# A change to a kernel

A Trainium2 kernel in raw Bass. Each change is traced through the code before it is run; then its result is given, and at the end why.

## The inputs

From the reference program:

~~~python
kernel_name = 'mk_cond_seq_d4_seqx_r2_28f49e'
~~~

The reference program's inputs, by name, type and shape:

~~~text
x: float32 [8, 512, 512]
cond_2048: float32 [8, 1024]
cond_1024: float32 [8, 512]
mask_BxS_ik0: int32 [8, 512]
mask_BxSx1_fk1: float32 [8, 512, 1]
mask_BxS_ff1: float32 [8, 512]
L0_cond_norm_scale: float32 [512]
L0_cond_norm_bias: float32 [512]
L0_cond_Wq: float32 [512, 512]
L0_cond_bq: float32 [512]
L0_cond_Wk: float32 [512, 512]
L0_cond_bk: float32 [512]
L0_cond_Wv: float32 [512, 512]
L0_cond_bv: float32 [512]
L0_cond_film_emb_W: float32 [1024, 1024]
L0_cond_film_emb_b: float32 [1024]
L0_cond_film_norm_scale: float32 [512]
L0_cond_film_norm_bias: float32 [512]
L0_cond_film_out_W: float32 [512, 512]
L0_cond_film_out_b: float32 [512]
L1_cond_ln_w: float32 [512]
L1_cond_ln_b: float32 [512]
L1_cond_Wq: float32 [512, 512]
L1_cond_bq: float32 [512]
L1_cond_Wk: float32 [512, 512]
L1_cond_bk: float32 [512]
L1_cond_Wv: float32 [512, 512]
L1_cond_bv: float32 [512]
L1_cond_W_emb: float32 [1024, 1024]
L1_cond_b_emb: float32 [1024]
L1_cond_ln2_w: float32 [512]
L1_cond_ln2_b: float32 [512]
L1_cond_W_out: float32 [512, 512]
L1_cond_b_out: float32 [512]
L2_cond_norm_w: float32 [512]
L2_cond_norm_b: float32 [512]
L2_cond_q_w: float32 [512, 512]
L2_cond_q_b: float32 [512]
L2_cond_k_w: float32 [512, 512]
L2_cond_k_b: float32 [512]
L2_cond_v_w: float32 [512, 512]
L2_cond_v_b: float32 [512]
L2_cond_emb_w: float32 [1024, 1024]
L2_cond_emb_b: float32 [1024]
L2_cond_sb_norm_w: float32 [512]
L2_cond_sb_norm_b: float32 [512]
L2_cond_out_w: float32 [512, 512]
L2_cond_out_b: float32 [512]
L3_cond_norm1_g: float32 [512]
L3_cond_norm1_b: float32 [512]
L3_cond_norm2_g: float32 [512]
L3_cond_norm2_b: float32 [512]
L3_cond_Wx: float32 [1024, 512]
L3_cond_bx: float32 [1024]
L3_cond_Wz: float32 [1024, 512]
L3_cond_bz: float32 [1024]
L3_cond_Wf: float32 [512, 1024]
L3_cond_bf: float32 [512]
L3_cond_Wada: float32 [1536, 1024]
L3_cond_bada: float32 [1536]
L3_cond_Wc1: float32 [1024, 1024]
L3_cond_bc1: float32 [1024]
L3_cond_Wc2: float32 [1024, 1024]
L3_cond_bc2: float32 [1024]
L3_cond_Wdbc1: float32 [96, 1024]
L3_cond_Wdt1: float32 [1024, 64]
L3_cond_bdt1: float32 [1024]
L3_cond_Alog1: float32 [1024, 16]
L3_cond_Dp1: float32 [1024]
L3_cond_Wdbc2: float32 [96, 1024]
L3_cond_Wdt2: float32 [1024, 64]
L3_cond_bdt2: float32 [1024]
L3_cond_Alog2: float32 [1024, 16]
L3_cond_Dp2: float32 [1024]
~~~

## The kernel

This version passes the check below. Parts that the changes do not touch are left out, as marked.

~~~python
import concourse.bass as bass
from concourse import mybir
from contextlib import ExitStack
F32 = mybir.dt.float32
I32 = mybir.dt.int32
ALU = mybir.AluOpType
ACT = mybir.ActivationFunctionType
AX = mybir.AxisListType
P = 128
B = 8
T = 512
D = 512
E = 1024
N = 16
R = 64
TT = T // P
DT = D // P
ET = E // P
EPS = 1e-5
NEG = -1.0e30
SP_CAP = 40.0
NW, NB, BQ, BK, FS, FH, N2W, N2B = range(8)
# ... lines 23 to 29 stand in the diff
        for engine in set(self.by):
            self.per[engine] = self.by.count(engine)
        self.n = len(self.by)
    def full(self, b, name, k=0):
        return (b + 1) * self.n + self.first[name] + k + 1
    def drained(self, b, name, k=0):
        at = self.first[name] + k
        engine = self.by[at]
        return engine, (b + 1) * self.per[engine] + self.by[: at + 1].count(engine)
    def before(self, b, name, k, ring):
        at = self.first[name] + k - ring
        if at >= 0:
            engine = self.by[at]
# ... lines 43 to 48 stand in the diff
    def take(self, name):
        self.held.append(self.nc.alloc_semaphore(name=name))
# ... lines 51 to 55 left out
def prologue(nc, sems, d, mod_all, banks):
    with ExitStack() as ctx:
        sb = lambda n, s, t=F32: ctx.enter_context(nc.sbuf_tensor("pro_" + n, s, t))
# ... lines 59 to 73 left out
        full, drained, mod_step, ada_ready = sem("full"), sem("drained"), sem("mod_step"), sem("ada_ready")
# ... lines 75 to 77 left out
        with nc.Block() as block:
# ... lines 79 to 151 left out
            def _(dve):
# ... lines 153 to 187 left out
                for s in range(2):
                    for m in range(8):
# ... lines 190 to 193 left out
                        dve.tensor_copy(fused[i % 2][:, :], banks[3 + i % 2][:, :]).then_inc(fused_ready, 1)
                dve.wait_ge(fused_full, 18)
                dve.tensor_tensor(mod_all["bzc"][:, :], banks[5][:, 0:16], mod_all["ssm_cols"][:, BC:BC + 16], ALU.add)
def attention_layer(nc, sems, d, mod_all, banks, layer, x_in, x_out):
    H = (16, 8, 16)[layer]
# ... lines 199 to 209 stand in the diff
    HG = 4
    NG = H // HG
    UNITS = TT * H
    with ExitStack() as ctx:
        sb = lambda n, s, t=F32: ctx.enter_context(nc.sbuf_tensor(pre + n, s, t))
# ... lines 215 to 217 left out
        rows = sb("rows", [P, 3, D])
# ... lines 219 to 221 left out
        keep_in = sb("keep_in", [P, B * TT], I32 if layer == 0 else F32)
        keep = sb("keep", [P, B * TT])
# ... lines 224 to 235 stand in the diff
        y_stats = sb("y_stats", [P, TT, 6])
        y_mv = sb("y_mv", [P, TT, 2])
        y_rstd = sb("y_rstd", [P, TT])
        k_max = sb("k_max", [P, DT])
        k_sum = sb("k_sum", [P, DT])
        q_max = sb("q_max", [P, TT, H])
        q_sum = sb("q_sum", [P, TT, H])
# ... lines 243 to 253 stand in the diff
        x_loaded = [sem(f"x_loaded{j}") for j in range(2)]
        mask_loaded = [sem(f"mask_loaded{j}") for j in range(2)]
        x_stored = [sem(f"x_stored{j}") for j in range(2)]
        psum_full = sem("psum_full")
        drained = {"act": sem("act_drained"), "dve": sem("dve_drained")}
        mask_ready, stats_ready, mv_ready = sem("mask_ready"), sem("stats_ready"), sem("mv_ready")
        var_ready, rstd_ready, xn_ready, xb_ready = sem("var_ready"), sem("rstd_ready"), sem("xn_ready"), sem("xb_ready")
        k_max_ready, k_exp_ready, rk_ready = sem("k_max_ready"), sem("k_exp_ready"), sem("rk_ready")
        k_norm_ready = sem("k_norm_ready")
        q_max_ready, q_sub_ready, q_exp_ready = sem("q_max_ready"), sem("q_sub_ready"), sem("q_exp_ready")
        q_sum_ready, v_ready, out_ready = sem("q_sum_ready"), sem("v_ready"), sem("out_ready")
# ... lines 265 to 267 left out
        pt_full, pt_ready, pv_done, y_drained = sem("pt_full"), sem("pt_ready"), sem("pv_done"), sem("y_drained")
        def wait_bank(pe, b, name, k):
# ... lines 270 to 288 stand in the diff
        def transposes(pe, b, name, src):
            for k in range(4):
                wait_bank(pe, b, name, k)
                for i in range(4):
                    last = pe.transpose(bank_of(name, k)[:, i * P:(i + 1) * P], src[:, i, k * P:(k + 1) * P],
                                        ident[:, :])
                last.then_inc(psum_full, 1)
        def project_t(pe, b, name, weight):
            for m in range(DT):
                wait_bank(pe, b, name, m)
                for k in range(DT):
                    last = pe.matmul(bank_of(name, m)[:, :], weight[:, k, m * P:(m + 1) * P], xn_t[:, k, :],
                                     start=(k == 0), stop=(k == DT - 1))
                last.then_inc(psum_full, 1)
        def project(pe, b, name, src_t, weight):
            for t in range(TT):
                wait_bank(pe, b, name, t)
                for k in range(DT):
                    last = pe.matmul(bank_of(name, t)[:, :], src_t[:, k, t * P:(t + 1) * P], weight[:, k, :],
                                     start=(k == 0), stop=(k == DT - 1))
                last.then_inc(psum_full, 1)
        def attention_pe(pe, b):
            pe.wait_ge(*wait_drained(b, "Q", DT - 1))
            def scores(g):
                quad, t = g // TT, g % TT
                for i in range(HG):
                    if g > 0:
                        pe.wait_ge(s_drained, b * UNITS + g * HG + i - HG + 1)
                    head = slice(dh * i, dh * (i + 1))
# ... lines 318 to 399 left out
        with nc.Block() as block:
            @block.sync
            def _(sp):
# ... lines 403 to 408 left out
                sp.dma_start(rows[:, :, :].rearrange("p r n -> p (r n)"),
                             d["att_rows"][layer:layer + 1, :].broadcast_to([P, 3 * D])).then_inc(w_loaded, 16)
                sp.dma_start(ident[:, :], d["ident"]).then_inc(w_loaded, 16)
                sp.dma_start(block_mask[:, :], d["block_masks"][:, 1 if dh == 64 else 0, :]).then_inc(w_loaded, 16)
                sp.dma_start(keep_in[:, :], d[f"mask{layer}_t"]).then_inc(w_loaded, 16)
                def load(b, j):
# ... lines 415 to 449 stand in the diff
            def _(pool):
# ... lines 451 to 521 stand in the diff
                            wait_bank(pe, b, "A", g)
# ... lines 523 to 553 stand in the diff
                    dve.tensor_scalar(keep[:, :], keep_in[:, :], 1.0, None, ALU.not_equal).then_inc(const_ready, 1)
# ... lines 555 to 557 left out
                col = lambda v, k: cols[:, v * DT + k:v * DT + k + 1]
                def norm_stats(b, src, out, agg, stats_sem, agg_sem):
                    for t in range(TT):
                        dve.bn_stats(out[:, t, :], src[:, t, :]).then_inc(stats_sem, 1)
                    for t in range(TT):
# ... lines 563 to 569 stand in the diff
                                          ).then_inc(mask_ready, 1)
# ... lines 571 to 603 stand in the diff
                        dve.wait_ge(rk_ready, b + 1)
# ... lines 605 to 608 left out
                    for t in range(TT):
                        dve.wait_ge(psum_full, st.full(b, "V", t))
                        dve.tensor_tensor(v_tm[:, t, :], bank_of("V", t)[:, :], rows[:, 1, :], ALU.add
                                          ).then_inc(drained["dve"], 1)
                        dve.wait_ge(*wait_drained(b, "V", t))
                        dve.tensor_scalar(v_tm[:, t, :], v_tm[:, t, :], keep[:, bass.ds(b * TT + t, 1)], None, ALU.mult
                                          ).then_inc(v_ready, 1)
# ... lines 616 to 623 stand in the diff
                            dve.wait_ge(psum_full, st.full(b, "A", g))
                            if layer == 0:
                                ins = dve.tensor_tensor(attn[:, g, :], bank_of("A", g)[:, 0:P], block_mask[:, :],
                                                        ALU.mult)
                            else:
                                ins = dve.scalar_tensor_tensor(attn[:, g, :], bank_of("A", g)[:, 0:P],
                                                               k_sum[:, g:g + 1], block_mask[:, :], ALU.mult, ALU.mult)
                            ins.then_inc(drained["dve"], 1)
                        dve.wait_ge(q_sum_ready, 2 * b + 2)
                        for t in range(TT):
                            dve.wait_ge(psum_full, st.full(b, "Y", t))
                            dve.tensor_tensor(y[:, t, :].rearrange("p (h e) -> p h e", e=dh),
                                              bank_of("Y", t)[:, :].rearrange("p (h e) -> p h e", e=dh),
                                              q_sum[:, t, :].unsqueeze(2).broadcast_to([P, H, dh]), ALU.mult
# ... lines 638 to 656 stand in the diff
    plan = []
    for p in range(PARTS):
        plan += [(f"Z1{p}", 2, "act"), (f"O{p}", 1, "dve")]
# ... lines 660 to 662 left out
    st = Stages(plan)
    RING = 2
    def bank_of(name, k):
        return banks[6 if name[:2] == "Z1" else 7 if name[0] == "O" else 6 + (st.first[name] + k) % RING]
    GE = 4
    UNITS = 4
    STEPS = UNITS * N
# ... lines 670 to 673 left out
    with ExitStack() as ctx:
        sb = lambda n, s, t=F32: ctx.enter_context(nc.sbuf_tensor("ssm_" + n, s, t))
# ... lines 676 to 689 left out
        skip, xs, xn = work[:, 0], work[:, 1], work[:, 2]
        x = sb("x", [P, TT, D])
        xn_t = sb("xn_t", [P, DT, T])
# ... lines 693 to 709 left out
        w_loaded, const_ready, passed = sem("w_loaded"), sem("const_ready"), sem("passed")
        half_ready, w_out_loaded = sem("half_ready"), sem("w_out_loaded")
        x_loaded, x_stored, ada_loaded, gate_loaded = sem("x_loaded"), sem("x_stored"), sem("ada_loaded"), sem("gate_loaded")
        resid_stored, resid_loaded = sem("resid_stored"), sem("resid_loaded")
        ring_loaded = [sem(f"ring_loaded{i}") for i in range(2)]
        full = sem("full")
        drained = {"act": sem("act_drained"), "dve": sem("dve_drained")}
        stats_ready, mv_ready, var_ready, rstd_ready = sem("stats_ready"), sem("mv_ready"), sem("var_ready"), sem("rstd_ready")
        stats2_ready, mv2_ready, var2_ready, rstd2_ready = sem("stats2_ready"), sem("mv2_ready"), sem("var2_ready"), sem("rstd2_ready")
        xn_ready, xs_ready, xn2_ready, resid_ready = sem("xn_ready"), sem("xs_ready"), sem("xn2_ready"), sem("resid_ready")
# ... lines 720 to 724 left out
        silu_ready, gated, out_ready = sem("silu_ready"), sem("gated"), sem("out_ready")
        def wait_drained(b, name, k):
            engine, count = st.drained(b, name, k)
            return drained[engine], count
        def ring_count(b, name, i):
            return (b * 12 + (BUILT[name] * 4 + 4) + i + 1) * 16
        def batches(eng, before, body, after):
            before()
            body(0, True, False)
            with eng.Fori(1, B - 1) as b:
# ... lines 735 to 755 stand in the diff
                sp.dma_start(ident[:, :], d["ident"]).then_inc(w_loaded, 16)
# ... lines 757 to 759 left out
                sp.dma_start(bf_row[:, :], d["bf_row"].broadcast_to([P, D])).then_inc(w_loaded, 16)
# ... lines 761 to 836 left out
                def norms(b):
                    rsqrt(b, mv, rstd, mv_ready, var_ready, rstd_ready)
                    rsqrt(b, mv2, rstd2, mv2_ready, var2_ready, rstd2_ready)
                    rows = lambda row: row.unsqueeze(1).broadcast_to([P, TT, D])
                    pool.tensor_tensor(skip, xs, rows(bf_row[:, :]), ALU.add).then_inc(resid_ready, 1)
                    pool.wait_ge(resid_ready, b * 3 + 1)
                    pool.tensor_tensor(skip, skip, rows(ada[:, 2, :]), ALU.mult).then_inc(resid_ready, 1)
                    pool.wait_ge(resid_ready, b * 3 + 2)
                    pool.wait_ge(xn_ready, (b + 1) * TT)
                    pool.tensor_tensor(x[:, :, :], skip, x[:, :, :], ALU.add).then_inc(resid_ready, 1)
# ... lines 847 to 864 left out
                def body(b, first, last):
                    pool.wait_ge(resid_ready, (b + 1) * 3)
                    pool.wait_ge(full, st.full(b - 1, "T", DT - 1))
                    direction(b, 0)
                    if not last:
                        pool.wait_ge(x_loaded, (b + 2) * 16)
                        norms(b + 1)
                        pool.wait_ge(resid_ready, (b + 2) * 3)
                        pool.wait_ge(full, st.full(b, "T", DT - 1))
                    direction(b, 1)
# ... lines 875 to 878 left out
            def _(act):
# ... lines 880 to 885 left out
                def drain(b, name, k, out, func, bank=None, **kw):
                    act.wait_ge(full, st.full(b, name, k))
                    act.activation(out, bank_of(name, k if bank is None else bank)[:, :], func, **kw
                                   ).then_inc(drained["act"], 1)
# ... lines 890 to 898 left out
                    out = tile({"Z0": z[0], "Z1": z[1], "MX": mx}[name])
# ... lines 900 to 908 left out
                def norms(b):
                    for k in range(DT):
                        drain(b, "T", k, xn_t[:, k, :], ACT.Identity, scale=cols[:, G2 + k:G2 + k + 1],
                              bias=cols[:, B2 + k:B2 + k + 1])
# ... lines 913 to 946 left out
                def deltas(b, sums):
                    sums()
                    if not isinstance(b, int) or b >= 0:
                        act.wait_ge(gated, (b + 1) * ET)
                    act.wait_ge(*wait_drained(b, "Z0", ET - 1))
                    softplus((b + 1) * 2, direct=True)
                def before():
                    for j in range(2):
                        load_ring("Z0", j, j)
                    around_front(act, drained["act"], "act", lambda: norms(-1),
                                 lambda: [drain_tile(-1, "Z0", m, m % 2, "Z1") for m in range(ET)], deltas)
                def body(b, first, last):
                    act.wait_ge(dbu_ready, SPARE + b * STEPS)
                    unit(b, 0, 0, "Z1", "MX")
                    act.wait_ge(full, st.full(b, "Y00", 0))
                    unit(b, 0, 1, "MX", None if last else "Z0")
                    act.wait_ge(*wait_drained(b, "MX", ET - 1))
                    for m in range(ET):
# ... lines 965 to 977 stand in the diff
                        deltas(b, lambda: None)
                act.preload_act_table_set("natural_log_exp_and_others")
                batches(act, before, body, lambda: None)
            @block.tensor
            def _(pe):
                pe.sem_inc(turned, 1)
# ... lines 984 to 993 left out
                def norms(b):
                    pe.wait_ge(xn2_ready, (b + 2) * TT)
                    for k in range(DT):
                        wait_bank(b, "T", k)
                        for t in range(TT):
                            last = pe.transpose(bank_of("T", k)[:, t * P:(t + 1) * P], xn[:, t, k * P:(k + 1) * P], ident[:, :])
                        last.then_inc(full, 1)
# ... lines 1001 to 1024 left out
                def unit(b, s, g, name, first=False):
# ... lines 1026 to 1041 left out
                    if name == "Z1":
                        pe.wait_ge(*wait_drained(b - 1, "DL0", ET - 1))
                        for p in range(PARTS):
                            for j in range(2):
                                if 2 * p + j > 0:
                                    pe.wait_ge(*wait_drained(b, f"Z1{p if j else p - 1}", 1 - j))
# ... lines 1048 to 1054 stand in the diff
                            wait_bank(b, name, k)
                        pe.sem_inc(passed, 1)
                        base = st.drained(b, name, 0)[1]
# ... lines 1058 to 1075 left out
                        tile(-1, "Z0", m // 2, m % 2)
                def deltas(b, sums):
                    pe.wait_ge(*wait_drained(b, "Z0", ET - 1))
                    dbc(b, 0)
                    sums()
                    dbc_turned(b, 0)
                    dl(b, 0)
# ... lines 1083 to 1085 left out
                def body(b, first, last):
                    unit(b, 0, 0, "Z1", first)
                    sums(b, 0, 0)
                    unit(b, 0, 1, "MX")
                    pe.wait_ge(*wait_drained(b, f"Z1{PARTS - 1}", 1))
                    dbc(b, 1)
# ... lines 1092 to 1098 stand in the diff
                    dl(b, 1)
                    if not last:
                        pe.wait_ge(*wait_drained(b, "T", DT - 1))
                        pe.sem_inc(passed, 1)
                    unit(b, 1, 0, None)
                    sums(b, 1, 0)
# ... lines 1105 to 1120 stand in the diff
                batches(pe, before, body, after)
            @block.vector
            def _(dve):
                dve.sem_inc(added, TT)
                dve.sem_inc(scanned, SCANNED)
# ... lines 1126 to 1200 left out
                def unit(b, s, g, first=False):
# ... lines 1202 to 1226 left out
                    if (s, g) == (0, 0):
                        for n in range(2, N, 2):
                            scan(base + n, 0)
                            add(base + n - 1, n - 1)
                            scan(base + n + 1, 1)
# ... lines 1232 to 1238 stand in the diff
                            n = pair * 2
                            scan(base + n, 0)
                            add(base + n - 1, n - 1)
                            scan(base + n + 1, 1)
                            add(base + n, n)
                    add(base + N - 1, N - 1)
# ... lines 1245 to 1251 stand in the diff
                        dve.tensor_tensor(y_sum[:, g * GE + e, :], bank_of(f"Y{s}{g}", e)[:, :],
                                          y_sum[:, g * GE + e, :], ALU.add).then_inc(drained["dve"], 1)
                def gating(b, g):
                    dve.wait_ge(*wait_drained(b, f"Y1{g}", GE - 1))
                    for m in range(g * GE, (g + 1) * GE):
                        dve.wait_ge(silu_ready, b * ET + m + 1)
                        dve.tensor_tensor(mx[:, m, :], y_sum[:, m, :], mx[:, m, :], ALU.mult).then_inc(gated, 1)
                def deltas(b, sums):
                    dbc(b, 0, None if isinstance(b, int) and b < 0 else b * 32 + 32)
                    sums()
                    dbc_turned(b, 0)
                    softplus(b, 0, (b + 1) * 2)
                    dve.wait_ge(*wait_drained(b, "TC0", 0))
# ... lines 1265 to 1269 left out
                def body(b, first, last):
# ... lines 1271 to 1289 left out
                    unit(b, 1, 0)
                    sums(b, 1, 0)
# ... lines 1292 to 1300 stand in the diff
                    for t in range(TT):
                        output(B, t)
                batches(dve, before, body, after)
def program(nc, d, out):
    with ExitStack() as ctx:
        banks = [ctx.enter_context(nc.psum_tensor(f"bank{i}", [P, 512], F32)) for i in range(8)]
        sb = lambda n, s: ctx.enter_context(nc.sbuf_tensor(n, s, F32))
# ... lines 1308 to 1336 left out
    col = lambda a: a.reshape(-1, P).T
# ... lines 1338 to 1386 left out
~~~

## The check

Each version is built for the chip and then run in the instruction-level simulator with its race detector on. The run must end, and the outputs must be finite and agree with the reference within bounds. A version can fail by a data race, a semaphore race, a deadlock, NaN or inf, wrong values, a read of memory that it has not written, or a refusal by the build. The simulator fills memory that was never written with NaN and refuses most reads of bytes that still belong to an earlier tile.

## Change 1, to the kernel above

~~~diff
--- before.py
+++ after.py
@@ -23,7 +23,7 @@
 G2, B2, BX, BC, BZ, BDT, DPC = 0, 4, 8, 16, 32, 40, 56
 class Stages:
     def __init__(self, plan):
-        self.first, self.by, self.per = {}, [], {}
+        self.plan, self.first, self.by, self.per = plan, {}, [], {}
         for name, n, engine in plan:
             self.first[name] = len(self.by)
             self.by += [engine] * n
@@ -43,6 +43,16 @@
             return engine, (b + 1) * self.per[engine] + self.by[: at + 1].count(engine)
         engine = self.by[at + self.n]
         return engine, b * self.per[engine] + self.by[: at + self.n + 1].count(engine)
+def absent(stages, eng, semaphore, by, b, first, n=1):
+    plan = stages.plan
+    at = [i[0] for i in plan].index(first)
+    count = lambda part: sum(k for _, k, engine in part if by in ("pe", engine))
+    if not count(plan[at:at + n]):
+        return
+    before = (b + 1) * count(plan) + count(plan[:at])
+    if not isinstance(before, int) or before > 0:
+        eng.wait_ge(semaphore, before)
+    eng.sem_inc(semaphore, count(plan[at:at + n]))
 class LayerSemaphores:
     def __init__(self, nc):
         self.nc, self.held = nc, []
@@ -199,11 +209,11 @@
     dh = D // H
     linear = layer < 2
     if linear:
-        plan = [("T", 4, "act"), ("K", 4, "dve"), ("Q", 4, "dve"), ("V", 4, "dve"), ("TK", 4, "act"),
-                ("A", 4, "dve"), ("TQ", 4, "act"), ("Y", 4, "dve"), ("TY", 4, "act"), ("O", 4, "dve")]
+        plan = [("V", 4, "dve"), ("TK", 4, "act"), ("TQ", 4, "act"), ("A", 4, "dve"), ("Y", 4, "dve"),
+                ("T", 4, "act"), ("K", 4, "dve"), ("TY", 4, "act"), ("Q", 4, "dve"), ("O", 4, "dve")]
     else:
-        plan = [("T", 4, "act"), ("K", 4, "act"), ("Q", 4, "act"), ("V", 4, "dve"),
-                ("YT", 4, "dve"), ("TY", 4, "act"), ("O", 4, "dve")]
+        plan = [("V", 4, "dve"), ("YT", 4, "dve"), ("T", 4, "act"), ("K", 4, "act"),
+                ("TY", 4, "act"), ("Q", 4, "act"), ("O", 4, "dve")]
     st = Stages(plan)
     bank_of = lambda name, k: banks[(st.first[name] + k) % 8]
     pre = f"l{layer}_"
@@ -224,12 +234,12 @@
         mask_in = [sb(f"mask_in{j}", [P, T], I32 if layer == 0 else F32) for j in range(2)]
         mask_add = sb("mask_add", [P, T])
         x = [sb(f"x{j}", [P, TT, D]) for j in range(2)]
+        out = [sb(f"out{j}", [P, TT, D]) for j in range(2)]
         xn = sb("xn", [P, TT, D])
         xn_t = sb("xn_t", [P, DT, T])
         k_t = sb("k_t", [P, DT, T])
         v_tm = sb("v_tm", [P, TT, D])
         q_t = sb("q_t", [P, DT, T])
-        attn = sb("attn", [P, DT, P])
         stats = sb("stats", [P, TT, 6])
         mv = sb("mv", [P, TT, 2])
         rstd = sb("rstd", [P, TT])
@@ -243,11 +253,12 @@
         if linear:
             k_tm, q_tm, y = (sb(n, [P, TT, D]) for n in ("k_tm", "q_tm", "y"))
             h_t = sb("h_t", [P, DT, T])
+            attn = sb("attn", [P, DT, P])
         else:
             prob = sb("prob", [P, 2 * HG, T])
             prob_t = sb("prob_t", [P, 2, HG, TT, T])
             y_t = sb("y_t", [P, DT, T])
-            y, h_t = xn, xn_t
+            y, h_t = prob[:, 0:TT, :], prob[:, TT:2 * TT, :]
             s_max = sb("s_max", [P, TT * H])
         w_loaded, const_ready, passed = sem("w_loaded"), sem("const_ready"), sem("passed")
         half_ready = sem("half_ready")
@@ -270,19 +281,16 @@
             if linear:
                 engine, count = st.before(b, name, k, 8)
                 pe.wait_ge(drained[engine], count)
-            elif name == "T":
-                engine, count = st.drained(b - 1, "O", k)
-                pe.wait_ge(drained[engine], count)
-            elif name == "K":
-                engine, count = st.drained(b - 1, "TY", k)
-                pe.wait_ge(drained[engine], count)
-            elif name in ("Q", "V", "O"):
-                engine, count = st.drained(b, {"Q": "T", "V": "K", "O": "YT"}[name], k)
-                pe.wait_ge(drained[engine], count)
+            elif name in ("K", "TY", "Q", "O"):
+                pe.wait_ge(*wait_drained(b, {"K": "YT", "TY": "T", "Q": "K", "O": "TY"}[name], k))
+            elif name == "V":
+                pe.wait_ge(*wait_drained(b - 1, "O", k))
         def batches(eng, body):
-            with eng.Fori(0, B // 2) as pair:
+            with eng.Fori(0, B // 2 - 1) as pair:
                 for j in range(2):
-                    body(pair * 2 + j, pair, j)
+                    body(pair * 2 + j, pair, j, False)
+            body(B - 2, B // 2 - 1, 0, False)
+            body(B - 1, B // 2 - 1, 1, True)
         def wait_drained(b, name, k):
             engine, count = st.drained(b, name, k)
             return drained[engine], count
@@ -415,35 +423,23 @@
                     sp.dma_start(x[j][:, :, :], x_in[b].rearrange("(t p) n -> p t n", p=P)).then_inc(x_loaded[j], 16)
                     sp.dma_start(mask_in[j][:, :], d[f"mask{layer}"][b].broadcast_to([P, T])).then_inc(mask_loaded[j], 16)
                 load(0, 0)
+                load(1, 1)
+                def body(b, pair, j, more):
+                    if more:
+                        sp.wait_ge(xb_ready, b + 1)
+                        sp.sem_inc(passed, 1)
+                        sp.wait_ge(mask_ready, b + 2)
+                        sp.sem_inc(passed, 1)
+                        load(b + 2, j)
+                    sp.wait_ge(out_ready, (b + 1) * TT)
+                    sp.sem_inc(passed, 1)
+                    sp.dma_start(x_out[b].rearrange("(t p) n -> p t n", p=P), out[j][:, :, :]
+                                 ).then_inc(x_stored[j], 16)
                 with sp.Fori(0, B // 2 - 1) as pair:
                     for j in range(2):
-                        b = pair * 2 + j
-                        if j == 0:
-                            sp.wait_ge(x_stored[1], pair * 16 + 16)
-                            sp.sem_inc(passed, 1)
-                            sp.wait_ge(mask_ready, b + 1)
-                            sp.sem_inc(passed, 1)
-                            load(b + 1, 1)
-                        sp.wait_ge(out_ready, (b + 1) * TT)
-                        sp.sem_inc(passed, 1)
-                        sp.dma_start(x_out[b].rearrange("(t p) n -> p t n", p=P), x[j][:, :, :]
-                                     ).then_inc(x_stored[j], 16)
-                        if j == 0:
-                            sp.wait_ge(x_stored[0], pair * 16 + 32)
-                            sp.sem_inc(passed, 1)
-                            sp.wait_ge(mask_ready, b + 2)
-                            sp.sem_inc(passed, 1)
-                            load(b + 2, 0)
-                b = B - 2
-                sp.wait_ge(x_stored[1], B // 2 * 16)
-                sp.wait_ge(mask_ready, b + 1)
-                sp.sem_inc(passed, 1)
-                load(b + 1, 1)
+                        body(pair * 2 + j, pair, j, True)
                 for j in range(2):
-                    sp.wait_ge(out_ready, (b + j + 1) * TT)
-                    sp.sem_inc(passed, 1)
-                    sp.dma_start(x_out[b + j].rearrange("(t p) n -> p t n", p=P), x[j][:, :, :]
-                                 ).then_inc(x_stored[j], 16)
+                    body(B - 2 + j, B // 2 - 1, j, False)
                 for j in range(2):
                     sp.wait_ge(x_stored[j], B // 2 * 16 + 16)
             @block.gpsimd
@@ -451,71 +447,108 @@
                 pool.memset(minus_half[:, :], -0.5).then_inc(half_ready, 1)
                 pool.wait_ge(half_ready, 1)
                 pool.wait_ge(w_loaded, 9 * 16)
-                def body(b, pair, j):
+                def norms(b, pair, j):
                     pool.wait_ge(mv_ready, (b + 1) * TT)
                     pool.sem_inc(passed, 1)
                     pool.tensor_scalar(rstd[:, :], mv[:, :, 1], EPS, 0.0, ALU.add, ALU.add).then_inc(var_ready, 1)
                     pool.wait_ge(var_ready, b + 1)
                     pool.tensor_tensor(rstd[:, :], rstd[:, :], minus_half[:, :], ALU.pow).then_inc(rstd_ready, 1)
+                    pool.wait_ge(x_stored[j], pair * 16 + 16)
+                    pool.sem_inc(passed, 1)
                     pool.wait_ge(xn_ready, (b + 1) * TT)
-                    pool.tensor_tensor(x[j][:, :, :], x[j][:, :, :],
+                    pool.tensor_tensor(out[j][:, :, :], x[j][:, :, :],
                                        rows[:, 2, :].unsqueeze(1).broadcast_to([P, TT, D]), ALU.add
                                        ).then_inc(xb_ready, 1)
+                def body(b, pair, j, last):
+                    if not last:
+                        norms(b + 1, pair + j, 1 - j)
                     pool.wait_ge(y_mv_ready, (b + 1) * TT)
                     pool.sem_inc(passed, 1)
                     pool.tensor_scalar(y_rstd[:, :], y_mv[:, :, 1], EPS, 0.0, ALU.add, ALU.add).then_inc(y_var_ready, 1)
                     pool.wait_ge(y_var_ready, b + 1)
                     pool.tensor_tensor(y_rstd[:, :], y_rstd[:, :], minus_half[:, :], ALU.pow).then_inc(y_rstd_ready, 1)
+                norms(0, 0, 0)
                 batches(pool, body)
             @block.scalar
             def _(act):
-                act.sem_inc(drained["act"], st.per["act"])
                 act.wait_ge(w_loaded, 9 * 16)
                 col = lambda v, k: cols[:, v * DT + k:v * DT + k + 1]
                 def drain(b, name, k, out, func, **kw):
                     act.wait_ge(psum_full, st.full(b, name, k))
                     act.activation(out, bank_of(name, k)[:, :], func, **kw).then_inc(drained["act"], 1)
-                def body(b, pair, j):
+                def next_norms(b):
                     for k in range(DT):
                         drain(b, "T", k, xn_t[:, k, :], ACT.Identity, scale=col(NW, k), bias=col(NB, k))
+                def next_k(b):
+                    for k in range(DT):
+                        drain(b, "K", k, k_t[:, k, :], ACT.Identity, bias=col(BK, k))
+                def next_q(b):
+                    for k in range(DT):
+                        drain(b, "Q", k, q_t[:, k, :], ACT.Identity, bias=col(BQ, k))
+                def next_exps(b):
+                    act.wait_ge(k_max_ready, 2 * (b + 2))
+                    for k in range(DT):
+                        act.activation(k_t[:, k, :], k_t[:, k, :], ACT.Exp, bias=k_max[:, k:k + 1],
+                                       accum_out=k_sum[:, k:k + 1]).then_inc(k_exp_ready, 1)
+                    for t in range(TT):
+                        act.wait_ge(q_sub_ready, (b + 1) * TT + t + 1)
+                        act.activation(q_tm[:, t, :], q_tm[:, t, :], ACT.Exp).then_inc(q_exp_ready, 1)
+                def body(b, pair, j, last):
                     if linear:
-                        act.wait_ge(k_max_ready, 2 * (b + 1))
-                        for k in range(DT):
-                            act.activation(k_t[:, k, :], k_t[:, k, :], ACT.Exp, bias=k_max[:, k:k + 1],
-                                           accum_out=k_sum[:, k:k + 1]).then_inc(k_exp_ready, 1)
-                        for t in range(TT):
-                            act.wait_ge(q_sub_ready, b * TT + t + 1)
-                            act.activation(q_tm[:, t, :], q_tm[:, t, :], ACT.Exp).then_inc(q_exp_ready, 1)
                         for t in range(TT):
                             drain(b, "TK", t, k_tm[:, t, :], ACT.Copy)
                         for k in range(DT):
                             drain(b, "TQ", k, q_t[:, k, :], ACT.Copy)
                     else:
-                        for k in range(DT):
-                            drain(b, "K", k, k_t[:, k, :], ACT.Identity, bias=col(BK, k))
-                        for k in range(DT):
-                            drain(b, "Q", k, q_t[:, k, :], ACT.Identity, bias=col(BQ, k))
                         attention_act(act, b)
+                    if last:
+                        absent(st, act, drained["act"], "act", b, "T", 2)
+                    else:
+                        next_norms(b)
+                        if not linear:
+                            next_k(b)
                     for k in range(DT):
                         drain(b, "TY", k, h_t[:, k, :], ACT.Silu,
                               scale=mod_all["gain"][:, layer, k, bass.ds(b, 1)],
                               bias=mod_all["shift"][:, layer, k, bass.ds(b, 1)])
+                    if last:
+                        absent(st, act, drained["act"], "act", b, "Q", 1)
+                    elif linear:
+                        next_exps(b)
+                    else:
+                        next_q(b)
+                first = [i[0] for i in plan].index("T")
+                absent(st, act, drained["act"], "act", -1, plan[0][0], first)
+                next_norms(-1)
+                if not linear:
+                    next_k(-1)
+                absent(st, act, drained["act"], "act", -1, "TY", 1)
+                if linear:
+                    next_exps(-1)
+                else:
+                    next_q(-1)
                 batches(act, body)
             @block.tensor
             def _(pe):
-                pe.sem_inc(psum_full, st.n)
                 pe.wait_ge(w_loaded, 9 * 16)
                 wq, wk, wv, wo = w
-                def body(b, pair, j):
-                    pe.wait_ge(xn_ready, (b + 1) * TT)
+                def next_k(b):
+                    pe.wait_ge(xn_ready, (b + 2) * TT)
                     transposes(pe, b, "T", xn)
                     pe.wait_ge(*wait_drained(b, "T", DT - 1))
                     project_t(pe, b, "K", wk)
+                def next_q(b):
                     if linear:
                         project(pe, b, "Q", xn_t, wq)
-                        project(pe, b, "V", xn_t, wv)
+                    else:
+                        project_t(pe, b, "Q", wq)
+                def body(b, pair, j, last):
+                    project(pe, b, "V", xn_t, wv)
+                    if linear:
                         pe.wait_ge(k_norm_ready if layer == 0 else k_exp_ready, (b + 1) * DT)
                         transposes(pe, b, "TK", k_t)
+                        pe.wait_ge(q_exp_ready, (b + 1) * TT)
+                        transposes(pe, b, "TQ", q_tm)
                         pe.wait_ge(v_ready, (b + 1) * TT)
                         pe.wait_ge(*wait_drained(b, "TK", TT - 1))
                         for g in range(DT):
@@ -523,31 +556,41 @@
                             for t in range(TT):
                                 k_part, v_part = (i[:, t, g * P:(g + 1) * P] for i in (k_tm, v_tm))
                                 lhs_t, rhs = (v_part, k_part) if layer == 0 else (k_part, v_part)
-                                last = pe.matmul(bank_of("A", g)[:, 0:P], lhs_t, rhs, start=(t == 0),
-                                                 stop=(t == TT - 1))
-                            last.then_inc(psum_full, 1)
-                        pe.wait_ge(q_exp_ready, (b + 1) * TT)
-                        transposes(pe, b, "TQ", q_tm)
+                                last_ins = pe.matmul(bank_of("A", g)[:, 0:P], lhs_t, rhs, start=(t == 0),
+                                                     stop=(t == TT - 1))
+                            last_ins.then_inc(psum_full, 1)
                         pe.wait_ge(*wait_drained(b, "A", DT - 1))
                         pe.wait_ge(*wait_drained(b, "TQ", DT - 1))
                         for t in range(TT):
                             wait_bank(pe, b, "Y", t)
                             for g in range(DT):
-                                last = pe.matmul(bank_of("Y", t)[:, g * P:(g + 1) * P], q_t[:, g, t * P:(t + 1) * P],
-                                                 attn[:, g, :], start=True, stop=True)
-                            last.then_inc(psum_full, 1)
-                    else:
-                        project_t(pe, b, "Q", wq)
-                        project(pe, b, "V", xn_t, wv)
+                                last_ins = pe.matmul(bank_of("Y", t)[:, g * P:(g + 1) * P],
+                                                     q_t[:, g, t * P:(t + 1) * P], attn[:, g, :],
+                                                     start=True, stop=True)
+                            last_ins.then_inc(psum_full, 1)
+                    else:
                         attention_pe(pe, b)
+                    if last:
+                        absent(st, pe, psum_full, "pe", b, "T", 2)
+                    else:
+                        next_k(b)
                     pe.wait_ge(yn_ready, (b + 1) * TT)
                     transposes(pe, b, "TY", y)
+                    if last:
+                        absent(st, pe, psum_full, "pe", b, "Q", 1)
+                    else:
+                        next_q(b)
                     pe.wait_ge(*wait_drained(b, "TY", DT - 1))
                     project(pe, b, "O", h_t, wo)
+                first = [i[0] for i in plan].index("T")
+                absent(st, pe, psum_full, "pe", -1, plan[0][0], first)
+                next_k(-1)
+                absent(st, pe, psum_full, "pe", -1, "TY", 1)
+                next_q(-1)
+                absent(st, pe, psum_full, "pe", -1, "O", 1)
                 batches(pe, body)
             @block.vector
             def _(dve):
-                dve.sem_inc(drained["dve"], st.per["dve"])
                 dve.sem_inc(mask_ready, 1)
                 dve.wait_ge(w_loaded, 9 * 16)
                 if layer == 0:
@@ -563,7 +606,7 @@
                         dve.wait_ge(stats_sem, b * TT + t + 1)
                         dve.sem_inc(passed, 1)
                         dve.bn_aggr(agg[:, t, :], out[:, t, :]).then_inc(agg_sem, 1)
-                def body(b, pair, j):
+                def mask(b, pair, j):
                     dve.wait_ge(mask_loaded[j], pair * 16 + 16)
                     if layer == 0:
                         dve.tensor_scalar(mask_add[:, :], mask_in[j][:, :], 1.0, NEG, ALU.is_equal, ALU.mult
@@ -571,33 +614,42 @@
                     else:
                         dve.tensor_scalar(mask_add[:, :], mask_in[j][:, :], 1.0, 1.0e6, ALU.subtract, ALU.mult
                                           ).then_inc(mask_ready, 1)
+                def norms(b, pair, j):
+                    if linear:
+                        mask(b, pair, j)
                     dve.wait_ge(x_loaded[j], pair * 16 + 16)
                     norm_stats(b, x[j], stats, mv, stats_ready, mv_ready)
                     dve.wait_ge(rstd_ready, b + 1)
                     for t in range(TT):
                         dve.tensor_scalar(xn[:, t, :], x[j][:, t, :], mv[:, t, 0:1], rstd[:, t:t + 1],
                                           ALU.subtract, ALU.mult).then_inc(xn_ready, 1)
-                    dve.wait_ge(mask_ready, b + 2)
-                    if linear:
-                        for k in range(DT):
-                            dve.wait_ge(psum_full, st.full(b, "K", k))
-                            dve.scalar_tensor_tensor(k_t[:, k, :], bank_of("K", k)[:, :], col(BK, k), mask_add[:, :],
-                                                     ALU.add, ALU.add).then_inc(drained["dve"], 1)
-                            dve.wait_ge(*wait_drained(b, "K", k))
-                            last = dve.reduce_max(k_max[:, k:k + 1], k_t[:, k, :], AX.X)
-                        last.then_inc(k_max_ready, 1)
-                        dve.wait_ge(k_max_ready, 2 * b + 1)
-                        dve.tensor_scalar(k_max[:, :], k_max[:, :], -1.0, None, ALU.mult).then_inc(k_max_ready, 1)
-                        for t in range(TT):
-                            dve.wait_ge(psum_full, st.full(b, "Q", t))
-                            dve.tensor_tensor(q_tm[:, t, :], bank_of("Q", t)[:, :], rows[:, 0, :], ALU.add
-                                              ).then_inc(drained["dve"], 1)
-                            dve.wait_ge(*wait_drained(b, "Q", t))
-                            heads = q_tm[:, t, :].rearrange("p (h e) -> p h e", e=dh)
-                            dve.tensor_reduce(q_max[:, t, :], heads, AX.X, ALU.max).then_inc(q_max_ready, 1)
-                            dve.wait_ge(q_max_ready, b * TT + t + 1)
-                            dve.tensor_tensor(heads, heads, q_max[:, t, :].unsqueeze(2).broadcast_to([P, H, dh]),
-                                              ALU.subtract).then_inc(q_sub_ready, 1)
+                def next_k(b):
+                    dve.wait_ge(mask_ready, b + 3)
+                    for k in range(DT):
+                        dve.wait_ge(psum_full, st.full(b, "K", k))
+                        dve.scalar_tensor_tensor(k_t[:, k, :], bank_of("K", k)[:, :], col(BK, k), mask_add[:, :],
+                                                 ALU.add, ALU.add).then_inc(drained["dve"], 1)
+                        dve.wait_ge(*wait_drained(b, "K", k))
+                        last = dve.reduce_max(k_max[:, k:k + 1], k_t[:, k, :], AX.X)
+                    last.then_inc(k_max_ready, 1)
+                    dve.wait_ge(k_max_ready, 2 * b + 3)
+                    dve.tensor_scalar(k_max[:, :], k_max[:, :], -1.0, None, ALU.mult).then_inc(k_max_ready, 1)
+                def next_q(b):
+                    for t in range(TT):
+                        dve.wait_ge(psum_full, st.full(b, "Q", t))
+                        dve.tensor_tensor(q_tm[:, t, :], bank_of("Q", t)[:, :], rows[:, 0, :], ALU.add
+                                          ).then_inc(drained["dve"], 1)
+                        dve.wait_ge(*wait_drained(b, "Q", t))
+                        heads = q_tm[:, t, :].rearrange("p (h e) -> p h e", e=dh)
+                        dve.tensor_reduce(q_max[:, t, :], heads, AX.X, ALU.max).then_inc(q_max_ready, 1)
+                        dve.wait_ge(q_max_ready, (b + 1) * TT + t + 1)
+                        dve.tensor_tensor(heads, heads, q_max[:, t, :].unsqueeze(2).broadcast_to([P, H, dh]),
+                                          ALU.subtract).then_inc(q_sub_ready, 1)
+                def body(b, pair, j, last):
+                    if not linear:
+                        mask(b, pair, j)
+                    if not last:
+                        norms(b + 1, pair + j, 1 - j)
                     if linear:
                         dve.wait_ge(k_exp_ready, (b + 1) * DT)
                         dve.reciprocal(k_sum[:, :], k_sum[:, :]).then_inc(rk_ready, 1)
@@ -616,8 +668,9 @@
                     if linear:
                         for t in range(TT):
                             dve.wait_ge(q_exp_ready, b * TT + t + 1)
-                            last = dve.reduce_sum(q_sum[:, t, :], q_tm[:, t, :].rearrange("p (h e) -> p h e", e=dh), AX.X)
-                        last.then_inc(q_sum_ready, 1)
+                            last_ins = dve.reduce_sum(q_sum[:, t, :], q_tm[:, t, :].rearrange("p (h e) -> p h e", e=dh),
+                                                      AX.X)
+                        last_ins.then_inc(q_sum_ready, 1)
                         dve.wait_ge(q_sum_ready, 2 * b + 1)
                         dve.reciprocal(q_sum[:, :, :], q_sum[:, :, :]).then_inc(q_sum_ready, 1)
                         for g in range(DT):
@@ -638,19 +691,33 @@
                                               ).then_inc(drained["dve"], 1)
                         dve.wait_ge(*wait_drained(b, "Y", TT - 1))
                     else:
+                        dve.wait_ge(mask_ready, b + 2)
                         attention_dve(dve, b)
                     norm_stats(b, y, y_stats, y_mv, y_stats_ready, y_mv_ready)
                     dve.wait_ge(y_rstd_ready, b + 1)
                     for t in range(TT):
                         dve.tensor_scalar(y[:, t, :], y[:, t, :], y_mv[:, t, 0:1], y_rstd[:, t:t + 1],
                                           ALU.subtract, ALU.mult).then_inc(yn_ready, 1)
+                    if last:
+                        absent(st, dve, drained["dve"], "dve", b, "T", 2)
+                        absent(st, dve, drained["dve"], "dve", b, "Q", 1)
+                    elif linear:
+                        next_k(b)
+                        next_q(b)
                     dve.wait_ge(xb_ready, b + 1)
                     for t in range(TT):
                         dve.wait_ge(psum_full, st.full(b, "O", t))
-                        ins = dve.tensor_tensor(x[j][:, t, :], bank_of("O", t)[:, :], x[j][:, t, :], ALU.add)
-                        ins.then_inc(drained["dve"], 1)
+                        dve.tensor_tensor(out[j][:, t, :], bank_of("O", t)[:, :], out[j][:, t, :], ALU.add
+                                          ).then_inc(drained["dve"], 1)
                     dve.wait_ge(*wait_drained(b, "O", TT - 1))
                     dve.sem_inc(out_ready, TT)
+                first = [i[0] for i in plan].index("T")
+                absent(st, dve, drained["dve"], "dve", -1, plan[0][0], first)
+                norms(0, 0, 0)
+                if linear:
+                    next_k(-1)
+                    next_q(-1)
+                absent(st, dve, drained["dve"], "dve", -1, "O", 1)
                 batches(dve, body)
 def ssm_layer(nc, sems, d, mod_all, banks, x_in, x_out):
     PARTS = 4
@@ -735,21 +802,12 @@
                 body(b, False, False)
             body(B - 1, False, True)
             after()
-        def absent(eng, name, by, b, first, n):
-            at = [i[0] for i in plan].index(first)
-            count = lambda stages: sum(k for _, k, engine in stages if by in ("pe", engine))
-            if not count(plan[at:at + n]):
-                return
-            before = (b + 1) * count(plan) + count(plan[:at])
-            if before > 0:
-                eng.wait_ge(name, before)
-            eng.sem_inc(name, count(plan[at:at + n]))
         def around_front(eng, name, by, norms, columns, deltas):
-            absent(eng, name, by, -1, "Z10", 13)
+            absent(st, eng, name, by, -1, "Z10", 13)
             norms()
-            absent(eng, name, by, -1, "DL1", 2)
+            absent(st, eng, name, by, -1, "DL1", 2)
             columns()
-            deltas(-1, lambda: absent(eng, name, by, -1, "Y11", 1))
+            deltas(-1, lambda: absent(st, eng, name, by, -1, "Y11", 1))
         with nc.Block() as block:
             @block.sync
             def _(sp):
@@ -965,13 +1023,13 @@
                         act.activation(mx[:, m, :], mx[:, m, :], ACT.Silu).then_inc(silu_ready, 1)
                     act.preload_act_table_set("natural_log_exp_and_others")
                     if last:
-                        absent(act, drained["act"], "act", b, "T", 1)
+                        absent(st, act, drained["act"], "act", b, "T", 1)
                     else:
                         norms(b)
                     softplus(b * 2 + 1)
                     unit(b, 1, 0, None)
                     if last:
-                        absent(act, drained["act"], "act", b, "Z0", 1)
+                        absent(st, act, drained["act"], "act", b, "Z0", 1)
                         unit(b, 1, 1, None)
                     else:
                         unit(b, 1, 1, "Z0", "Z1")
@@ -1048,7 +1106,7 @@
                                 tile(b, "Z1", p, j)
                                 turn(p, j, not first)
                             if first:
-                                absent(pe, full, "pe", b, f"O{p}", 1)
+                                absent(st, pe, full, "pe", b, f"O{p}", 1)
                         return
                     if name:
                         for k in range(RING):
@@ -1092,7 +1150,7 @@
                     sums(b, 0, 1)
                     dbc_turned(b, 1)
                     if last:
-                        absent(pe, full, "pe", b, "T", 1)
+                        absent(st, pe, full, "pe", b, "T", 1)
                         pe.wait_ge(*wait_drained(b, "TC1", 0))
                     else:
                         norms(b)
@@ -1105,16 +1163,16 @@
                     if last:
                         pe.wait_ge(*wait_drained(b, "Y10", GE - 1))
                         unit(b, 1, 1, None)
-                        absent(pe, full, "pe", b, "Z0", 2)
+                        absent(st, pe, full, "pe", b, "Z0", 2)
                         sums(b, 1, 1)
-                        absent(pe, full, "pe", b, "TC0", 2)
+                        absent(st, pe, full, "pe", b, "TC0", 2)
                     else:
                         unit(b, 1, 1, "Z0")
                         deltas(b, lambda: sums(b, 1, 1))
                 def after():
                     pe.wait_ge(gated, B * ET)
                     for t in range(TT):
-                        absent(pe, full, "pe", B, f"Z1{t}", 1)
+                        absent(st, pe, full, "pe", B, f"Z1{t}", 1)
                         if t > 0:
                             pe.wait_ge(*wait_drained(B, f"O{t - 1}", 0))
                         output(B, t)
@@ -1232,7 +1290,7 @@
                             if n % 4 == 0 and not first:
                                 output(b, n // 4 - 1)
                             elif n % 4 == 0:
-                                absent(dve, drained["dve"], "dve", b, f"O{n // 4 - 1}", 1)
+                                absent(st, dve, drained["dve"], "dve", b, f"O{n // 4 - 1}", 1)
                             add(base + n, n)
                     else:
                         with dve.Fori(1, N // 2) as pair:
@@ -1245,7 +1303,7 @@
                     if (s, g) == (0, 0) and not first:
                         output(b, PARTS - 1)
                     elif (s, g) == (0, 0):
-                        absent(dve, drained["dve"], "dve", b, f"O{PARTS - 1}", 1)
+                        absent(st, dve, drained["dve"], "dve", b, f"O{PARTS - 1}", 1)
                 def sums(b, s, g):
                     for e in range(GE):
                         dve.wait_ge(full, st.full(b, f"Y{s}{g}", e))
@@ -1292,9 +1350,9 @@
                     unit(b, 1, 1)
                     gating(b, 0)
                     if last:
-                        absent(dve, drained["dve"], "dve", b, "DBC0", 1)
+                        absent(st, dve, drained["dve"], "dve", b, "DBC0", 1)
                         last_sums(b)
-                        absent(dve, drained["dve"], "dve", b, "TC0", 2)
+                        absent(st, dve, drained["dve"], "dve", b, "TC0", 2)
                     else:
                         deltas(b, lambda: last_sums(b))
                 def after():
~~~

### Trace

1. Hunks in order.
   - `Stages` keeps `plan`.
   - A shared `absent(stages, eng, semaphore, by, b, first, n)` is added at top level.
   - Attention `plan`s are reordered. Linear: V, TK, TQ, A, Y, T, K, TY, Q, O (40 uses). Non-linear (layer 2): V, YT, T, K, TY, Q, O (28 uses).
   - `out[j]` is added, `attn` becomes linear only, and for layer 2 `y, h_t` become views of `prob`.
   - `wait_bank` gets new layer 2 predecessors; `batches` peels the last two batches and passes `last`.
   - sync: both x buffers are loaded at the start, then `load(b + 2, j)`; stores come from `out[j]`.
   - gpsimd: `norms(b + 1)` runs one batch ahead and writes `out[j]`.
   - scalar, tensor, vector: T, K and Q of batch b+1 are made inside body(b) as round b; round -1 is made before the loop; `absent` fills the gaps.
   - The SSM layer passes `st` to `absent`.

2. Linear plan counts. Per round ACT has TK, TQ, T, TY = 16; DVE has V, A, Y, K, Q, O = 24. DVE start: `absent(..., -1, plan[0][0], first)` with first = 5 adds V+A+Y = 12 with no wait (before = 0). K(-1) takes 13..16, Q(-1) 17..20, then `absent "O"` waits for 20 and adds 4, giving 24. PE start: +20, T to 24, K to 28, `absent "TY"` to 32, Q to 36, `absent "O"` to 40. V(0) is then `full(0,"V",0)` = 41. In the last batch DVE adds 4 at 8*24+12 and 4 at 8*24+16, then O runs. The linear counts agree with the issue order on all three engines.

3. Linear banks. Indices run 0..39 and 40 % 8 = 0, so the ring of 8 is regular. T(-1) index 20 waits for A(-1) at index 12: DVE count 5, met by the initial 12. TK(0) index 4 waits for O(-1): DVE count 21, met at 24. Each bank's predecessor is waited for.

4. Linear buffers, as questions. Can `xn` for batch b+1 be written while T(b-1) still reads it? DVE's `next_k(b-1)` did `dve.wait_ge(psum_full, st.full(b, "K", k))`; the Trainium skill's TensorE page states matmuls complete in program order, so T(b-1) is finished. `mask_add`: `next_k(b)` waits for `b + 3`; the initial 1 plus b+2 masks gives b+3. `k_max_ready`: `next_exps(-1)` wants 2 and next_k(-1) gives 2. `k_sum`: ACT rewrites it only after `k_max_ready` of the later `next_k`, which follows DVE's A drains. These hold.

5. x traffic. `load(b + 2, j)` waits for `xb_ready` b+1, the increment of gpsimd's read of `x[j]`, which itself waits for `xn_ready`; DVE's reads are covered. The loop covers b = 0..5, so loads reach batch 7. For `out[j]`, gpsimd waits `x_stored[j]` at `pair * 16 + 16`: 16 at pair 0. The final wait is B//2*16+16 = 80 against four stores of 16, so 16 is a starting value set in an omitted line (the passing code also waited for 16 before any store). Pair 1 needs 32, the first store. `norms(b + 1, pair + j, 1 - j)` at b=1 gives pair 1, j 0, correct; at b=6 it gives pair 3, j 1, correct.

6. Layer 2 counts. ACT has T, K, TY, Q = 16 per round; DVE has V, YT, O = 12. ACT start: `absent` over V, YT counts 0 for "act" and returns. T(-1) gives 4, K(-1) 8, `absent "TY"` 12, Q(-1) 16. So when body(0) begins, `drained["act"]` reaches 16, and Q(-1) holds batch 0's queries. PE start: +8, T 12, K 16, TY 20, Q 24, O 28.

7. Which round does layer 2 attention wait for? The printed, unaltered `attention_pe` begins `pe.wait_ge(*wait_drained(b, "Q", DT - 1))`. `drained(b, name, k)` returns `(b + 1) * self.per[engine] + self.by[: at + 1].count(engine)`. For b = 0, Q starts at index 20, at = 23, and by[:24] has 16 "act" entries: 16 + 16 = 32. In the earlier plan Q of round b was batch b's own Q, made before attention. Now batch 0's Q is round -1, whose count is 16; the wait names round 0, which holds batch 1's Q.

8. Can ACT reach 32 while PE stands there? PE in body(0): `project(pe, b, "V", xn_t, wv)` brings `psum_full` to 32, then `attention_pe(pe, b)` stops on `drained["act"]` >= 32. ACT in body(0): `attention_act(act, b)`, then `next_norms(b)`, whose first drain waits `st.full(0, "T", 0)` = 28+8+0+1 = 37. PE issues T(0) only in `next_k(b)`, after `attention_pe` returns. So counts 17..32 all depend on T, K, TY and Q of round 0, behind PE's wait.

9. Could another increment lift ACT's count? The body of `attention_act` is left out, but the plan gives ACT no use inside attention (YT is "dve"), and any such increments would make every later `drained` count disagree. From `body(0)` on, no `absent` on ACT adds before batch 7's body. The cycle is therefore closed at b = 0 on every schedule, in layer 2 only; layers 0 and 1 do not call `attention_pe`.

10. Layer 2 `xn`. DVE's body(0) runs `norms(1)` without a `next_k`. Between norms(0) and the second writes to `xn` it waits for its own `drained["dve"]` count of 8, `mask_loaded`, `x_loaded[1]`, its own stats and `rstd_ready` 2. gpsimd's side depends on `mv_ready`, `var_ready`, `x_stored`, `xn_ready`, none of them PE. PE's T(-1) transposes read `xn` of batch 0 with only `xn_ready` >= 4 ahead of them. No printed line orders that read before the overwrite, so a data race is possible here as well. For b >= 1 the O drains' `psum_full` wait orders it. PE normally finishes 16 short transposes while DVE and gpsimd do the statistics, so this overlap depends on timing.

11. Layer 2 views: `prob` is [P, 8, T]; `prob[:, 0:TT, :]` and `prob[:, TT:2 * TT, :]` are [P, 4, 512], the shapes `y` and `h_t` had. Their ordering against the probability reads lies in omitted lines. `out` adds 16 KiB per partition; the total cannot be formed. The SSM hunks pass `st` with unchanged arithmetic; the `isinstance` guard only permits loop variables.

12. Weighing: layers 0 and 1 trace cleanly. In layer 2 an unordered `xn` overwrite is possible at the first batch, while the stale round in `attention_pe` stops PE at 32 with ACT held at 16 on every schedule. The certain fault ranks first: the run is expected to stop in a deadlock, with a reported data race as the alternative.

Verdict before the run: it deadlocks (chance of passing: 3 in 100).

### Result

The version failed with a data race.

~~~text
RaceCondition: Single-core race (core 0)
WRITE(l2_xn) without proper synchronization with prior op READ(l2_xn) which is PE instruction #3041, but this WRITE is only synchronized with PE instructions through #3040.
Prior Instruction I-6983 :  PE Matmult wait:S[l2_xn_ready]>=4 out=[dt.float32@bank0_set:[[512, 128], [1, 128]]] in=[dt.float32@l2_ident_set:[[128, 128], [1, 128]], dt.float32@l2_xn_set:[[2048, 128], [1, 128]]] start_tensor_calc=True stop_tensor_calc=True is_transpose=True tile_size=(128, 128) tile_position=(0, 0) 
Current Instruction I-10317 : DVE TensorScalarPtr wait:S[l2_rstd_ready]>=R[DVE_tmp_10314] out=[dt.float32@l2_xn_set:[[2048, 128], [1, 512]]] in=[dt.float32@l2_x1_set:[[2048, 128], [1, 512]], dt.float32@l2_mv_set:[[8, 128], [1, 1]], dt.float32@l2_rstd_set:[[4, 128], [1, 1]]] op0=AluOpType.subtract reverse0=False op1=AluOpType.mult reverse1=False apply_transpose=False is_tensor_scalar_addr=False is_scalar_tensor_tensor=False is_tensor_tensor_scan=False negate_second_output=False  update:S[l2_xn_ready]++1
~~~

## Trying a fix

Step 10 found the reported race: the write of `l2_xn` is DVE's `norms(1)`, reading `l2_x1`; the unordered read is a T(-1) transpose, PE #3041. DVE needs `psum_full` through T of round b-1. Step 7's stale Q round in `attention_pe` remains behind it and needs b-1 too.

~~~diff
--- before.py
+++ after.py
@@ -317,5 +317,5 @@
                 last.then_inc(psum_full, 1)
         def attention_pe(pe, b):
-            pe.wait_ge(*wait_drained(b, "Q", DT - 1))
+            pe.wait_ge(*wait_drained(b - 1, "Q", DT - 1))
             def scores(g):
                 quad, t = g // TT, g % TT
@@ -649,4 +649,6 @@
                     if not linear:
                         mask(b, pair, j)
+                        if not last:
+                            dve.wait_ge(psum_full, st.full(b - 1, "T", DT - 1))
                     if not last:
                         norms(b + 1, pair + j, 1 - j)
~~~

For b = 0 the new DVE wait is `psum_full` 12, which T(-1) reaches before PE needs anything from `body(0)`. The Q wait becomes 16, which ACT reaches before its loop. Neither wait closes a cycle, and no count changes. The remaining risk lies in left-out attention lines: banks written by number, or `y` and `h_t` overlapping `prob` while it is in use. The matching swap of V and YT banks makes a pass likely. Chance of passing: 76 in 100.

The patched version failed with a data race.

~~~text
PsumBankConflict: PSUM bank conflict (core 0): PE WRITE(bank0) and the earlier DVE READ(bank0) both use PSUM bank 0, partitions 0-31, and nothing orders them: the earlier instruction is DVE instruction #1257 and engine PE is only synchronized with DVE instructions through #1243. Two engines may not access one 2048-byte PSUM bank within the same 32-partition quadrant at the same time, reads included and whether or not their bytes overlap (here partitions 0-127 on DVE and 0-127 on PE): the bank is one single-ported RAM per partition and the hardware does not arbitrate. On trn2 the NEFF runs to completion and NRT reports TRAINIUM_NC_ERROR_TYPE_PSUM_COLLISION (NRT_EXEC_COMPLETED_WITH_ERR, code 1004), a colliding read can return corrupted data and a colliding Activation or DVE write is mostly dropped; measured for every pairing of a PE write, an Activation read or write and a DVE read or write in one block, clean across quadrants and across banks. Order the two with a semaphore wait, or put them on different banks. (neuron-cc's scheduler fences such pairs, in a pass concourse does not run
~~~

### A second try, on top of the first

The first `xn` race is gone from the message; a fault it hid now shows, and the forecast's trust in swapped banks fell short. The print is cut and names no layer. The DVE read of bank 0, #1257, is likely layer 2's V(0) drain: after #1243, `body(0)` issues one mask, four `bn_stats`, four `bn_aggr` and four `xn` writes, so the V read is fourteenth. The PE write is likely the first score matmul, whose bank line is left out. Formerly Q used banks 0 to 3 and V banks 4 to 7, so the Q wait freed the score banks. The reordered plan puts V(b) in banks 0 to 3, directly before attention, while the Q wait only covers ACT. PE needs V(b) drained: DVE count 12 * (b + 1) + 4. Waiting at the head of `attention_pe` covers all four banks; restoring the plan would undo the change.

~~~diff
--- before.py
+++ after.py
@@ -318,4 +318,5 @@
         def attention_pe(pe, b):
             pe.wait_ge(*wait_drained(b - 1, "Q", DT - 1))
+            pe.wait_ge(*wait_drained(b, "V", DT - 1))
             def scores(g):
                 quad, t = g // TT, g % TT
~~~

At b = 0 the wait asks for DVE count 16. DVE starts at 12 and drains V before `attention_dve`, needing only `norms(1)` and PE's V, so no cycle closes. Banks 0 to 3 are then free for scores, and banks 4 to 7 follow Q(b - 1). Left-out lines must still order YT after the last use of its new banks, and the `prob` views after the probability reads; both likely hold through the drain of `y_t`. Chance of passing: 77 in 100.

The patched version passed the check.

The pass bears out three waits together: T before `norms`, Q of round b - 1, V before the scores; none was run alone, and the patched version was not run on a chip. The patch cures the faults but keeps the scores behind V's drains. That the scores use banks 0 to 3 is a guess, since the lines that choose their banks are left out. "needing only `norms(1)` and PE's V" is wrong: DVE also waits for `mask_loaded` and `psum_full` 12.

## Why change 1 failed

The first rule is the message's: a write must be ordered after the prior read. `full(-1, "T", 3)` is 0 + 8 + 3 + 1 = 12, and matmuls complete in program order, as step 4 says, so all of T(-1)'s reads are over at 12. In the first kernel DVE's `psum_full` waits for each batch's O, issued after T, came before the next batch's `xn` write.

The second rule is the bank message's, and the skill's PSUM page agrees: two engines may not access one bank within one quadrant at once. Before the change V lay in banks 4 to 7, likely apart from the first scores.

A chip could be harmed too, since the skill's overview page calls unsynchronized access to the same memory a real hazard; whether DVE overtakes PE there was not run.

The trace in hindsight. Step 10 found the pair exactly: "No printed line orders that read before the overwrite". It then played it down: "this overlap depends on timing". Step 12 ranked the deadlock first on that ground.

What went unchecked is how the check judges a race. It asks whether an order exists, so the speed of the transposes likely does not excuse the pair. Step 12 also did not ask whether PE's stop would hold back DVE's write. By the printed code it would not: `mask`, `norms(1)` and Pool's `norms` need nothing from PE.

The deadlock of steps 7 to 9 recounts correctly: 32 is awaited while ACT holds 16, and T(0) needs `psum_full` 37 against PE's 32. It was not run to its end. The patched version waits for 16 at b = 0 instead.

Step 3 recounted banks for the linear plan alone. The same count for layer 2 shows V moved from banks 4 to 7 into banks 0 to 3, with no printed wait for V's drains at the head of `attention_pe`. The first fault hid that one.

To carry over. When a stage is moved one batch ahead, check that the second write of each single buffer waits for the prologue's readers, and recount which bank each stage now shares with its neighbours. A conflicting pair on two engines that no wait or chain of waits orders counts as a race whatever the timing, and it can be met before a deadlock is, if the later access does not depend on the stalled engine.
